# A change to a kernel

A Trainium2 kernel in Tile for eight cores. Each change is traced through the code before it is run; then its result is given, and at the end why.

## The inputs

From the reference program:

~~~python
kernel_name = 'mk_hybrid_d1_jaxref_r8_64d692'
~~~

The reference program's inputs, by name, type and shape, before any split over the cores:

~~~text
L0_attn_a_x: bfloat16 [16, 256, 128]
L0_attn_a_wq: bfloat16 [128, 128]
L0_attn_a_bq: bfloat16 [128]
L0_attn_a_wk: bfloat16 [128, 128]
L0_attn_a_bk: bfloat16 [128]
L0_attn_a_wv: bfloat16 [128, 128]
L0_attn_a_bv: bfloat16 [128]
L0_attn_a_wo: bfloat16 [128, 128]
L0_attn_a_bo: bfloat16 [128]
L0_attn_b_W_qkv: bfloat16 [128, 384]
L0_attn_b_b_qkv: bfloat16 [384]
L0_attn_b_W_proj: bfloat16 [128, 128]
L0_attn_b_b_proj: bfloat16 [128]
L0_ffn_Wr: bfloat16 [128, 8]
L0_ffn_Wg: bfloat16 [8, 128, 512]
L0_ffn_Wu: bfloat16 [8, 128, 512]
L0_ffn_Wd: bfloat16 [8, 512, 128]
~~~

## The kernel

This version passes the check below.

~~~python
import math
import numpy as np
import ml_dtypes
from contextlib import ExitStack
from concourse import mybir
import concourse.bass as bass
import concourse.tile as tile
F32 = mybir.dt.float32
BF = mybir.dt.bfloat16
ALU = mybir.AluOpType
ACTF = mybir.ActivationFunctionType
AX = mybir.AxisListType
ALL = ("core_a", "core_b", "hbm")
DEPTH_SCALE = 1.0 / math.sqrt(12)
SAFE = 60.0
CAP = 128
def input_shard_spec():
    return {"L0_attn_a_x": (ALL, None, None)}
def kernel(tc, ins, outs):
    nc = tc.nc
    out = outs[0]
    x_in = ins["L0_attn_a_x"]
    V, S, T, G = nc.vector, nc.scalar, nc.tensor, nc.gpsimd
    st = ExitStack()
    with st:
        cst = st.enter_context(tc.tile_pool(name="cst", bufs=1))
        wk = st.enter_context(tc.tile_pool(name="wk", bufs=2))
        ps = st.enter_context(tc.tile_pool(name="ps", bufs=1, space=bass.MemoryType.PSUM))
        def psum(shape, dt, tag, name):
            return ps.tile(shape, dt, tag=tag, bufs={"s": 4, "po": 1, "m": 2, "y": 1}[tag], name=name)
        def after(a, b):
            tc.add_manual_dep(a.ins, b.ins.name,
                              mybir.DependencyInfo(mybir.DependencyClass.NoSync, mybir.DependencyReason.DATA),
                              reason="order")
        x_nat = cst.tile([128, 4, 128], BF, name="x_nat")
        for b in range(2):
            nc.sync.dma_start(x_nat[:, 2 * b:2 * b + 2, :], x_in[b, :, :].rearrange("(t p) c -> p t c", p=128))
        wA = cst.tile([128, 4, 128], BF, name="wA")
        kk = np.arange(128)
        tri = (kk[:, None] <= kk[None, :]).astype(np.float32)
        c_bf = np.concatenate([
            np.eye(128), tri, tri, np.ones((128, 128)), np.tile(np.arange(1, 129)[None, :], (128, 1)),
        ], axis=1).astype(ml_dtypes.bfloat16)
        c_bd = nc.inline_tensor(c_bf, name="c_bf")
        cb = cst.tile([128, 640], BF, name="cb")
        nc.scalar.dma_start(cb[:], c_bd[:, :])
        ident = cb[:, 0:128]
        triU = cb[:, 128:256]
        tri2 = cb[:, 128:384]
        ones = cb[0:1, 384:512]
        onesm = cb[:, 384:512]
        iota = cb[:, 512:640]
        for i, n in enumerate(("wq", "wk", "wv")):
            (nc.sync if i < 1 else nc.scalar).dma_start(wA[:, i, :], ins["L0_attn_a_" + n][:, :])
        bqk = cst.tile([128, 4], BF, name="bqk")
        for i, n in enumerate(("bq", "bk")):
            nc.sync.dma_start(bqk[:, i:i + 1], ins["L0_attn_a_" + n][:].rearrange("(c o) -> c o", o=1))
        c_f = np.zeros((128, 4 + 128 + 128), np.float32)
        for r in range(4):
            c_f[kk // 8 % 4 == r, r] = 1.0
        c_f[:, 4:132] = kk[:, None] // 8 == kk[None, :] // 8
        c_f[:, 132:260] = np.eye(128)
        c_fd = nc.inline_tensor(c_f, name="c_f")
        cf = cst.tile([128, 260], F32, name="cf")
        nc.scalar.dma_start(cf[:], c_fd[:, :])
        mskf = cf[:, 0:4]
        blkf = cf[:, 4:132]
        identf = cf[:, 132:260]
        brow = cst.tile([1, 4, 128], BF, name="brow")
        nc.sync.dma_start(brow[:, 0, :], ins["L0_attn_a_bv"][:].rearrange("(o c) -> o c", o=1))
        nc.scalar.dma_start(wA[:, 3, :], ins["L0_attn_a_wo"][:, :])
        nc.sync.dma_start(brow[:, 1, :], ins["L0_attn_a_bo"][:].rearrange("(o c) -> o c", o=1))
        x_prm = cst.tile([128, 2, 256], BF, name="x_prm")
        nc.sync.dma_start(x_prm[:], x_in[:, :, :].rearrange("b (p u) c -> p b (u c)", u=2))
        wr = cst.tile([128, 8], BF, name="wr")
        nc.sync.dma_start(wr[:], ins["L0_ffn_Wr"][:, :])
        wg = cst.tile([128, 8, 512], BF, name="wg")
        wu = cst.tile([128, 8, 512], BF, name="wu")
        wd = cst.tile([128, 8, 4, 128], BF, name="wd")
        for e in range(8):
            nc.sync.dma_start(wg[:, e, :], ins["L0_ffn_Wg"][e, :, :])
            nc.sync.dma_start(wu[:, e, :], ins["L0_ffn_Wu"][e, :, :])
            nc.sync.dma_start(wd[:, e, :, :], ins["L0_ffn_Wd"][e, :, :].rearrange("(p j) c -> p j c", j=4))
        wB = cst.tile([128, 384], BF, name="wB")
        nc.sync.dma_start(wB[:], ins["L0_attn_b_W_qkv"][:, :])
        wp = cst.tile([128, 128], BF, name="wp")
        nc.sync.dma_start(wp[:], ins["L0_attn_b_W_proj"][:, :])
        bqkvb = ins["L0_attn_b_b_qkv"]
        nc.sync.dma_start(bqk[:, 2:4], bqkvb[0:256].rearrange("(i c) -> c i", c=128))
        nc.sync.dma_start(brow[:, 2, :], bqkvb[256:384].rearrange("(o c) -> o c", o=1))
        nc.sync.dma_start(brow[:, 3, :], ins["L0_attn_b_b_proj"][:].rearrange("(o c) -> o c", o=1))
        onesf = cst.tile([1, 128], F32, name="onesf")
        V.memset(onesf[:], 1.0)
        mhalf = cst.tile([128, 4], F32, name="mhalf")
        V.memset(mhalf[:], -0.5)
        vaug = cst.tile([128, 4, 16, 9], BF, name="vaug")
        big8 = cst.tile([128, 4, 8], F32, name="big8")
        V.memset(big8[:], 3.0e38)
        okf = cst.tile([128, 8], F32, name="okf")
        res = cst.tile([128, 2, 256], F32, name="res")
        bqs = cst.tile([128, 1], F32, name="bqs")
        V.tensor_scalar(bqs[:], bqk[:, 0:1], 1.0 / math.sqrt(8.0), None, ALU.mult)
        PTs = [cst.tile([128, 16, 512], BF, name="PT%d" % b) for b in range(2)]
        def layernorm(src):
            st6 = wk.tile([128, 2, 6], F32, tag="st6", name="st6")
            mv = wk.tile([128, 2, 2], F32, tag="mv", name="mv")
            for i in range(2):
                V.bn_stats(st6[:, i, :], src[:, i, :])
            for i in range(2):
                V.bn_aggr(mv[:, i, :], st6[:, i, :])
            ve = wk.tile([128, 2], F32, tag="ve", name="ve")
            V.tensor_scalar_add(ve[:], mv[:, :, 1], 1e-5)
            rs = wk.tile([128, 2], F32, tag="rs", name="rs")
            G.tensor_tensor(rs[:], ve[:], mhalf[:, 0:2], ALU.pow)
            xn = wk.tile([128, 2, 128], BF, tag="xn", name="xn")
            for i in range(2):
                V.tensor_scalar(xn[:, i, :], src[:, i, :], mv[:, i, 0:1], rs[:, i:i + 1], ALU.subtract, ALU.mult)
            pt = psum([128, 2, 128], BF, "m", "pt")
            for i in range(2):
                T.transpose(pt[:, i, :], xn[:, i, :], ident)
            xT = wk.tile([128, 256], BF, tag="xT", name="xT")
            V.tensor_copy(xT[:], pt[:].rearrange("p n c -> p (n c)"))
            return xn, xT
        C = [dict(), dict()]
        def prep(b, kind):
            c = C[b]
            if kind == "a":
                xn, xT = layernorm(x_nat[:, 2 * b:2 * b + 2, :])
                Wq, Wk, Wv, Wout = (wA[:, i, :] for i in range(4))
                bq, bk = bqk[:, 0:1], bqk[:, 1:2]
                bv, bo = brow[:, 0, :], brow[:, 1, :]
            else:
                xn, xT = layernorm(res[:, b, :].rearrange("p (u c) -> p u c", u=2))
                Wq, Wk, Wv, Wout = wB[:, 0:128], wB[:, 128:256], wB[:, 256:384], wp[:]
                bq, bk = bqk[:, 2:3], bqk[:, 3:4]
                bv, bo = brow[:, 2, :], brow[:, 3, :]
            c["Wout"], c["bo"], c["xT"], c["Wv"], c["bv"] = Wout, bo, xT, Wv, bv
            yield
            pq = psum([128, 2, 256], F32, "m", "pq")
            T.matmul(pq[:, 1, :], Wk, xT[:], start=True, stop=True)
            T.matmul(pq[:, 0, :], Wq, xT[:], start=True, stop=True)
            qk = wk.tile([128, 2, 256], BF, tag="qk", name="qk")
            k4 = wk.tile([128, 4, 256], BF, tag="k4", name="k4")
            c["qk"], c["k4"] = qk, k4
            V.tensor_scalar(qk[:, 1, :], pq[:, 1, :], bk, None, ALU.add)
            qT = qk[:, 0, :]
            if kind == "a":
                S.activation(qT, pq[:, 0, :], ACTF.Identity, bias=bqs[:], scale=1.0 / math.sqrt(8.0))
            else:
                q32 = wk.tile([128, 256], F32, tag="q32", name="q32")
                V.tensor_scalar(q32[:], pq[:, 0, :], bq, None, ALU.add)
                sq = wk.tile([128, 256], F32, tag="sq", name="sq")
                fr = wk.tile([128, 3], F32, tag="fr", name="fr")
                V.tensor_tensor_reduce(sq[:], q32[:], q32[:], 1.0, 0.0, ALU.mult, ALU.add, fr[:, 0:1])
                V.tensor_reduce(fr[:, 2:3], xT[:], AX.X, ALU.add, apply_absolute_value=True)
                V.tensor_tensor_reduce(sq[:], qk[:, 1, :], qk[:, 1, :], 1.0, 0.0, ALU.mult, ALU.add, fr[:, 1:2])
                pf = psum([128, 512], F32, "m", "pf")
                T.matmul(pf[:, 0:2], blkf, fr[:, 0:2], start=True, stop=True)
                T.matmul(pf[0:1, 128:256], fr[:, 2:3], identf, start=True, stop=True)
                im = wk.tile([1, 2], F32, tag="im", name="im")
                V.reduce_max(im[:, 0:1], pf[0:1, 128:256], axis=AX.X)
                V.tensor_scalar(im[:, 1:2], im[:, 0:1], im[:, 0:1], 0.25, ALU.mult, ALU.mult)
                T.matmul(pf[:, 256:257], onesf[:], im[:, 1:2], start=True, stop=True)
                fs = wk.tile([128, 5], F32, tag="fs", name="fs")
                V.tensor_copy(fs[:, 0:2], pf[:, 0:2])
                V.tensor_scalar(fs[:, 2:3], pf[:, 256:257], fs[:, 0:1], None, ALU.mult)
                G.tensor_tensor(fs[:, 3:4], fs[:, 2:3], mhalf[:, 0:1], ALU.pow)
                V.tensor_scalar(qT, q32[:], fs[:, 3:4], None, ALU.mult)
                V.tensor_scalar(okf[:, 4 + b:5 + b], pf[:, 256:257], SAFE * SAFE, fs[:, 1:2], ALU.mult, ALU.is_ge)
            yield
            for r in range(4):
                V.tensor_scalar(k4[:, r, :], qk[:, 1, :], mskf[:, r:r + 1], None, ALU.mult)
            yield
        def vproj(b, kind):
            c = C[b]
            xT, Wv, bv = c["xT"], c["Wv"], c["bv"]
            pv = psum([128, 2, 128], F32, "m", "pv")
            for i in range(2):
                T.matmul(pv[:, i, :], xT[:, i * 128:(i + 1) * 128], Wv, start=True, stop=False)
                T.matmul(pv[:, i, :], ones, bv, start=False, stop=True)
            for i in range(2):
                V.tensor_copy(vaug[:, 2 * b + i, :, 0:8], pv[:, i, :].rearrange("p (h d) -> p h d", d=8))
            yield
        def scores(b, kind):
            c = C[b]
            k4, qT, PT = c["k4"], c["qk"][:, 0, :], PTs[b]
            c["exps"] = []
            for r in range(4):
                for g in range(4):
                    h = 4 * g + r
                    rows = slice(32 * g, 32 * g + 32)
                    p2 = psum([128, 512], F32, "s", "p2")
                    o = 128 if kind == "a" else 0
                    T.matmul(p2[:, o:256], k4[rows, r, 128:256], qT[rows, o:256], start=True, stop=True)
                    T.matmul(p2[:, 256:512], k4[rows, r, 0:128], qT[rows, :], start=True, stop=True)
                    c["exps"].append(S.activation(PT[:, h, o:512], p2[:, o:512], ACTF.Exp))
                if kind == "a":
                    d = PT[:].rearrange("p (g r) c -> p g r c", r=4)[:, :, r, 128:384]
                    V.tensor_tensor(d, d, tri2.unsqueeze(1).to_broadcast([128, 4, 256]), ALU.mult)
                yield
        def pv(b, kind):
            c, PT = C[b], PTs[b]
            po = psum([128, 2, 16, 9], F32, "po", "po")
            c["po"] = po
            for r in range(4):
                for g in range(4):
                    h = 4 * g + r
                    for u in range(2):
                        for kt in range(2):
                            blk = PT[:, h, 256 * (1 - kt):256 * (2 - kt)]
                            if kind == "a":
                                lh = blk.rearrange("p (c w) -> p c w", w=2)[:, :, u]
                            else:
                                lh = blk[:, u * 128:(u + 1) * 128]
                            T.matmul(po[:, u, h, :], lh, vaug[:, 2 * b + kt, h, :], start=(kt == 0), stop=(kt == 1))
                yield
        def fin(b, kind):
            c = C[b]
            po = c["po"]
            rd = wk.tile([128, 2, 16], F32, tag="rd", name="rd")
            V.reciprocal(rd[:], po[:, :, :, 8])
            on = wk.tile([128, 2, 16, 8], BF, tag="on", name="on")
            V.tensor_tensor(on[:], po[:, :, :, 0:8], rd[:].unsqueeze(3).to_broadcast([128, 2, 16, 8]), ALU.mult)
            pa = psum([128, 2, 128], BF, "m", "pa")
            for u in range(2):
                T.transpose(pa[:, u, :], on[:, u].rearrange("p h d -> p (h d)"), ident)
            aT = wk.tile([128, 2, 128], BF, tag="aT", name="aT")
            V.tensor_copy(aT[:], pa[:])
            pr = psum([128, 2, 128], F32, "m", "pr")
            for u in range(2):
                T.matmul(pr[:, u, :], aT[:, u, :], c["Wout"], start=True, stop=False)
                T.matmul(pr[:, u, :], ones, c["bo"], start=False, stop=True)
            src = x_prm if kind == "a" else res
            V.tensor_tensor(res[:, b, :], src[:, b, :], pr[:].rearrange("p u c -> p (u c)"), ALU.add)
            yield
        def bound_a(b):
            qk = C[b]["qk"]
            mq = wk.tile([128, 3], F32, tag="mq", name="mq")
            V.tensor_reduce(mq[:, 0:2].unsqueeze(2), qk[:], AX.X, ALU.max, apply_absolute_value=True)
            V.tensor_tensor(mq[:, 2:3], mq[:, 0:1], mq[:, 1:2], ALU.mult)
            pm = psum([128, 1], F32, "m", "pmx")
            T.matmul(pm[:], blkf, mq[:, 2:3], start=True, stop=True)
            V.tensor_scalar(okf[:, b:b + 1], pm[:], SAFE, None, ALU.is_le)
            yield
        def route(b, fi):
            c = C[b]
            xn, xT = layernorm(res[:, b, :].rearrange("p (u c) -> p u c", u=2))
            yield
            pl = psum([128, 2, 8], F32, "m", "pl")
            for t in range(2):
                T.matmul(pl[:, t, :], xT[:, t * 128:(t + 1) * 128], wr[:], start=True, stop=True)
            lg = wk.tile([128, 2, 8], F32, tag="lg", name="lg")
            V.tensor_copy(lg[:], pl[:])
            t8 = wk.tile([128, 2, 8], F32, tag="t8", name="t8")
            for t in range(2):
                V.max(t8[:, t, :], lg[:, t, :])
            bb = big8[:, 2 * b:2 * b + 2, :]
            V.tensor_copy(bb[:, :, 0:2], t8[:, :, 0:2])
            lr = wk.tile([128, 2, 8], F32, tag="lr", name="lr")
            for t in range(2):
                V.match_replace(lr[:, t, :], bb[:, t, :], lg[:, t, :], -3.0e38)
            sel = wk.tile([128, 2, 8], BF, tag="sel", name="sel")
            V.tensor_tensor(sel[:], lr[:], lg[:], ALU.not_equal)
            yield
            pp = psum([128, 2, 8], F32, "m", "pp")
            T.matmul(pp[:, 0, :], triU, sel[:, 0, :], start=True, stop=True)
            T.matmul(pp[:, 1, :], onesm, sel[:, 0, :], start=True, stop=False)
            T.matmul(pp[:, 1, :], triU, sel[:, 1, :], start=False, stop=True)
            pm = wk.tile([128, 2, 8], F32, tag="pm", name="pm")
            V.tensor_tensor(pm[:], pp[:], sel[:], ALU.mult)
            GG = wk.tile([128, 2, 8, 128], BF, tag="GG", name="GG")
            xg = wk.tile([128, 8, 128], BF, tag="xg", name="xg")
            ST = wk.tile([128, 8, 256], BF, tag="ST", name="ST")
            gt = wk.tile([128, 8], F32, tag="gt", name="gt")
            c["rt"] = (xg, ST, gt)
            for hf in range(2):
                es = slice(4 * hf, 4 * hf + 4)
                for e in range(4 * hf, 4 * hf + 4):
                    for t in range(2):
                        V.tensor_scalar(GG[:, t, e, :], iota, pm[:, t, e:e + 1], None, ALU.is_equal)
                px = psum([128, 4, 128], F32, "m", "px")
                for t in range(2):
                    T.matmul(px[:], xn[:, t, :], GG[:, t, es, :], start=(t == 0), stop=(t == 1))
                S.copy(xg[:, es, :], px[:])
                yield
            sm = wk.tile([128, 2], F32, tag="sm", name="sm")
            V.tensor_reduce(sm[:].unsqueeze(2), t8[:, :, 0:2], AX.X, ALU.add)
            ld = wk.tile([128, 2, 8], F32, tag="ld", name="ld")
            V.scalar_tensor_tensor(ld[:], lg[:], 2.0, sm[:].unsqueeze(2).to_broadcast([128, 2, 8]), ALU.mult, ALU.subtract)
            th = wk.tile([128, 2, 8], F32, tag="th", name="th")
            S.activation(th[:], ld[:], ACTF.Tanh, scale=0.5)
            cw = wk.tile([128, 2, 8], BF, tag="cw", name="cw")
            V.scalar_tensor_tensor(cw[:], th[:], 1.0, sel[:], ALU.add, ALU.mult)
            pg = psum([128, 8], F32, "m", "pgt")
            for e in range(8):
                for t in range(2):
                    T.matmul(pg[:, e:e + 1], GG[:, t, e, :], cw[:, t, e:e + 1], start=(t == 0), stop=(t == 1))
            V.tensor_scalar(gt[:], pg[:], 0.5 * DEPTH_SCALE, None, ALU.mult)
            for hf in range(2):
                es = slice(4 * hf, 4 * hf + 4)
                pS = psum([128, 4, 2, 128], BF, "m", "pS")
                for e in range(4):
                    for t in range(2):
                        T.transpose(pS[:, e, t, :], GG[:, t, 4 * hf + e, :], ident)
                S.copy(ST[:, es, :], pS[:].rearrange("p e t c -> p e (t c)"))
                yield
            mx = wk.tile([128, 1], F32, tag="mxp", name="mxp")
            V.tensor_reduce(mx[:], pm[:], AX.XY, ALU.max)
            k = (2 if fi == 0 else 6) + b
            V.tensor_scalar(okf[:, k:k + 1], mx[:], float(CAP), None, ALU.is_le)
            yield
        def experts(b, dst):
            c = C[b]
            xg, ST, gt = c["rt"]
            py = psum([128, 2, 128], F32, "y", "py")
            c["silus"] = []
            for e in range(8):
                pg = psum([128, 4, 128], F32, "s", "pg")
                pu = psum([128, 4, 128], F32, "s", "pu")
                for j in range(4):
                    T.matmul(pg[:, j, :], wg[:, e, j::4], xg[:, e, :], start=True, stop=True)
                for j in range(4):
                    T.matmul(pu[:, j, :], wu[:, e, j::4], xg[:, e, :], start=True, stop=True)
                sg = wk.tile([128, 4, 128], BF, tag="sg", bufs=3, name="sg")
                c["silus"].append(S.activation(sg[:], pg[:], ACTF.Silu))
                hh = wk.tile([128, 4, 128], BF, tag="hh", bufs=3, name="hh")
                V.tensor_tensor(hh[:], sg[:], pu[:], ALU.mult)
                pe = psum([128, 128], F32, "po", "pe")
                for j in range(4):
                    T.matmul(pe[:], hh[:, j, :], wd[:, e, j, :], start=(j == 0), stop=(j == 3))
                yb = wk.tile([128, 128], BF, tag="yb", bufs=3, name="yb")
                S.activation(yb[:], pe[:], ACTF.Copy, scale=gt[:, e:e + 1])
                for u in range(2):
                    T.matmul(py[:, u, :], ST[:, e, u * 128:(u + 1) * 128], yb[:], start=(e == 0 and u == 0), stop=(e == 7), skip_group_check=True)
                yield
            V.tensor_tensor(dst[:, b, :], res[:, b, :], py[:].rearrange("p u c -> p (u c)"), ALU.add)
            yield
        def run(*gens):
            for g in gens:
                for _ in g:
                    pass
        def chain(*gens):
            for g in gens:
                yield from g
        def zeros(b):
            G.memset(vaug[:, 2 * b:2 * b + 2, :, 8:9], 1.0)
            G.memset(PTs[b][:, :, 0:128], 0.0)
            yield
        def step(*gens):
            for g in gens:
                next(g, None)
        mine = cst.tile([128, 2, 256], BF, name="mine")
        lastsilu = None
        for fi, kind in enumerate("ab"):
            sc0, sc1 = scores(0, kind), scores(1, kind)
            p0, p1 = pv(0, kind), pv(1, kind)
            if kind == "a":
                run(prep(0, kind))
                q1 = prep(1, kind)
                side = chain(vproj(0, kind), zeros(0), q1, vproj(1, kind), zeros(1))
            else:
                q1 = None
                side = chain(prep(1, kind), vproj(1, kind))
            step(sc0, side, side, side, sc0, side, p0, side, sc0, side, p0, side, sc0, p0)
            run(side)
            step(sc1, p0, p0)
            if lastsilu is not None:
                after(C[0]["exps"][0], lastsilu)
            after(C[1]["exps"][0], C[0]["exps"][-1])
            r0 = chain(fin(0, kind), route(0, fi))
            step(r0, r0, sc1, p1, r0, r0, sc1, p1, r0, r0, sc1, p1, r0, r0)
            lastexp = C[1]["exps"][-1]
            dst = res if fi == 0 else mine
            x0 = experts(0, dst)
            r1 = chain(p1, fin(1, kind), route(1, fi))
            step(r1, r1, x0, r1, x0, r1)
            run(r0)
            for _ in range(8):
                step(r1, x0)
            run(r1, x0)
            after(C[0]["silus"][0], lastexp)
            x1 = experts(1, dst)
            if kind == "a":
                side = chain(prep(0, "b"), vproj(0, "b"), bound_a(0), bound_a(1))
            else:
                side = iter(())
            step(x1)
            for _ in range(9):
                step(x1, side)
            run(x1, side)
            after(C[1]["silus"][0], C[0]["silus"][-1])
            lastsilu = C[1]["silus"][-1]
        every = cst.tile([128, 8, 512], BF, name="every")
        with tc.collective(replica_groups=[list(range(8))], shared_outs=[every[:]], sems=1) as cc:
            (recv,) = cc.sems
            cc.remote_dma_broadcast_einops(every[:], mine[:].rearrange("p b c -> p (b c)"), remote_sem=recv, repeat="R p f -> S p R f")
            cc.wait_inc(recv, 16, acquire=[every[:]])
        nc.sync.dma_start(out[:, :, :].rearrange("(r b) (p u) c -> p r b (u c)", b=2, u=2),
                          every[:].rearrange("p r (b f) -> p r b f", b=2))
~~~

## The check

Each version is built for the chip and then run in the instruction-level simulator with its race detector on. The run must end, and the outputs must be finite and agree with the reference within bounds. A version can fail by a data race, a semaphore race, a deadlock, NaN or inf, wrong values, a read of memory that it has not written, or a refusal by the build. The simulator fills memory that was never written with NaN and refuses most reads of bytes that still belong to an earlier tile. Tile gives a tile its slot at its first write; tiles of one tag take their slots in the order in which the code first writes them, while other ready work may be reordered; a deadlock over slots is found when the kernel is built.

## Change 1, to the kernel above

~~~diff
--- before.py
+++ after.py
@@ -47,7 +47,6 @@
         ident = cb[:, 0:128]
         triU = cb[:, 128:256]
         tri2 = cb[:, 128:384]
-        ones = cb[0:1, 384:512]
         onesm = cb[:, 384:512]
         iota = cb[:, 512:640]
         for i, n in enumerate(("wq", "wk", "wv")):
@@ -66,10 +65,12 @@
         mskf = cf[:, 0:4]
         blkf = cf[:, 4:132]
         identf = cf[:, 132:260]
-        brow = cst.tile([1, 4, 128], BF, name="brow")
-        nc.sync.dma_start(brow[:, 0, :], ins["L0_attn_a_bv"][:].rearrange("(o c) -> o c", o=1))
+        bbc = cst.tile([128, 4, 128], BF, name="bbc")
+        def bload(i, ap):
+            nc.sync.dma_start(bbc[:, i, :], ap.rearrange("(o c) -> o c", o=1).to_broadcast([128, 128]))
+        bload(0, ins["L0_attn_a_bv"][:])
         nc.scalar.dma_start(wA[:, 3, :], ins["L0_attn_a_wo"][:, :])
-        nc.sync.dma_start(brow[:, 1, :], ins["L0_attn_a_bo"][:].rearrange("(o c) -> o c", o=1))
+        bload(1, ins["L0_attn_a_bo"][:])
         x_prm = cst.tile([128, 2, 256], BF, name="x_prm")
         nc.sync.dma_start(x_prm[:], x_in[:, :, :].rearrange("b (p u) c -> p b (u c)", u=2))
         wr = cst.tile([128, 8], BF, name="wr")
@@ -87,16 +88,19 @@
         nc.sync.dma_start(wp[:], ins["L0_attn_b_W_proj"][:, :])
         bqkvb = ins["L0_attn_b_b_qkv"]
         nc.sync.dma_start(bqk[:, 2:4], bqkvb[0:256].rearrange("(i c) -> c i", c=128))
-        nc.sync.dma_start(brow[:, 2, :], bqkvb[256:384].rearrange("(o c) -> o c", o=1))
-        nc.sync.dma_start(brow[:, 3, :], ins["L0_attn_b_b_proj"][:].rearrange("(o c) -> o c", o=1))
+        bload(2, bqkvb[256:384])
+        bload(3, ins["L0_attn_b_b_proj"][:])
         onesf = cst.tile([1, 128], F32, name="onesf")
         V.memset(onesf[:], 1.0)
         mhalf = cst.tile([128, 4], F32, name="mhalf")
         V.memset(mhalf[:], -0.5)
         vaug = cst.tile([128, 4, 16, 9], BF, name="vaug")
-        big8 = cst.tile([128, 4, 8], F32, name="big8")
-        V.memset(big8[:], 3.0e38)
+        dumi = cst.tile([128, 4], F32, name="dumi")
+        V.memset(dumi[:], 0.0)
+        resb = cst.tile([128, 2, 256], F32, name="resb")
+        okt = cst.tile([128, 8], F32, name="okt")
         okf = cst.tile([128, 8], F32, name="okf")
+        V.memset(okt[:], 1.0)
         res = cst.tile([128, 2, 256], F32, name="res")
         bqs = cst.tile([128, 1], F32, name="bqs")
         V.tensor_scalar(bqs[:], bqk[:, 0:1], 1.0 / math.sqrt(8.0), None, ALU.mult)
@@ -122,19 +126,25 @@
             V.tensor_copy(xT[:], pt[:].rearrange("p n c -> p (n c)"))
             return xn, xT
         C = [dict(), dict()]
+        def addb(b, kind):
+            src = x_prm if kind == "a" else res
+            i = 1 if kind == "a" else 3
+            V.tensor_tensor(resb[:, b, :].rearrange("p (u c) -> p u c", u=2), src[:, b, :].rearrange("p (u c) -> p u c", u=2),
+                            bbc[:, i, :].unsqueeze(1).to_broadcast([128, 2, 128]), ALU.add)
+            yield
         def prep(b, kind):
             c = C[b]
             if kind == "a":
                 xn, xT = layernorm(x_nat[:, 2 * b:2 * b + 2, :])
                 Wq, Wk, Wv, Wout = (wA[:, i, :] for i in range(4))
                 bq, bk = bqk[:, 0:1], bqk[:, 1:2]
-                bv, bo = brow[:, 0, :], brow[:, 1, :]
+                bv = bbc[:, 0, :]
             else:
                 xn, xT = layernorm(res[:, b, :].rearrange("p (u c) -> p u c", u=2))
                 Wq, Wk, Wv, Wout = wB[:, 0:128], wB[:, 128:256], wB[:, 256:384], wp[:]
                 bq, bk = bqk[:, 2:3], bqk[:, 3:4]
-                bv, bo = brow[:, 2, :], brow[:, 3, :]
-            c["Wout"], c["bo"], c["xT"], c["Wv"], c["bv"] = Wout, bo, xT, Wv, bv
+                bv = bbc[:, 2, :]
+            c["Wout"], c["xT"], c["Wv"], c["bv"] = Wout, xT, Wv, bv
             yield
             pq = psum([128, 2, 256], F32, "m", "pq")
             T.matmul(pq[:, 1, :], Wk, xT[:], start=True, stop=True)
@@ -176,10 +186,9 @@
             xT, Wv, bv = c["xT"], c["Wv"], c["bv"]
             pv = psum([128, 2, 128], F32, "m", "pv")
             for i in range(2):
-                T.matmul(pv[:, i, :], xT[:, i * 128:(i + 1) * 128], Wv, start=True, stop=False)
-                T.matmul(pv[:, i, :], ones, bv, start=False, stop=True)
-            for i in range(2):
-                V.tensor_copy(vaug[:, 2 * b + i, :, 0:8], pv[:, i, :].rearrange("p (h d) -> p h d", d=8))
+                T.matmul(pv[:, i, :], xT[:, i * 128:(i + 1) * 128], Wv, start=True, stop=True)
+            V.tensor_tensor(vaug[:, 2 * b:2 * b + 2, :, 0:8], pv[:].rearrange("p t (h d) -> p t h d", d=8),
+                            bv.rearrange("p (h d) -> p h d", d=8).unsqueeze(1).to_broadcast([128, 2, 16, 8]), ALU.add)
             yield
         def scores(b, kind):
             c = C[b]
@@ -195,8 +204,9 @@
                     T.matmul(p2[:, 256:512], k4[rows, r, 0:128], qT[rows, :], start=True, stop=True)
                     c["exps"].append(S.activation(PT[:, h, o:512], p2[:, o:512], ACTF.Exp))
                 if kind == "a":
+                    eng = V if b == 0 else G
                     d = PT[:].rearrange("p (g r) c -> p g r c", r=4)[:, :, r, 128:384]
-                    V.tensor_tensor(d, d, tri2.unsqueeze(1).to_broadcast([128, 4, 256]), ALU.mult)
+                    eng.tensor_tensor(d, d, tri2.unsqueeze(1).to_broadcast([128, 4, 256]), ALU.mult)
                 yield
         def pv(b, kind):
             c, PT = C[b], PTs[b]
@@ -228,10 +238,8 @@
             V.tensor_copy(aT[:], pa[:])
             pr = psum([128, 2, 128], F32, "m", "pr")
             for u in range(2):
-                T.matmul(pr[:, u, :], aT[:, u, :], c["Wout"], start=True, stop=False)
-                T.matmul(pr[:, u, :], ones, c["bo"], start=False, stop=True)
-            src = x_prm if kind == "a" else res
-            V.tensor_tensor(res[:, b, :], src[:, b, :], pr[:].rearrange("p u c -> p (u c)"), ALU.add)
+                T.matmul(pr[:, u, :], aT[:, u, :], c["Wout"], start=True, stop=True)
+            V.tensor_tensor(res[:, b, :], resb[:, b, :], pr[:].rearrange("p u c -> p (u c)"), ALU.add)
             yield
         def bound_a(b):
             qk = C[b]["qk"]
@@ -244,51 +252,65 @@
             yield
         def route(b, fi):
             c = C[b]
-            xn, xT = layernorm(res[:, b, :].rearrange("p (u c) -> p u c", u=2))
-            yield
+            src = res[:, b, :].rearrange("p (u c) -> p u c", u=2)
+            st6 = wk.tile([128, 2, 6], F32, tag="st6", name="st6")
+            mv = wk.tile([128, 2, 2], F32, tag="mv", name="mv")
+            xc = wk.tile([128, 2, 128], BF, tag="xc", name="xc")
+            pt = psum([128, 2, 128], BF, "m", "pt")
+            for i in range(2):
+                V.bn_stats(st6[:, i, :], src[:, i, :])
+                V.bn_aggr(mv[:, i, :], st6[:, i, :])
+                V.tensor_scalar(xc[:, i, :], src[:, i, :], mv[:, i, 0:1], None, ALU.subtract)
+                T.transpose(pt[:, i, :], xc[:, i, :], ident)
+            xT = wk.tile([128, 256], BF, tag="xT", name="xT")
+            V.tensor_copy(xT[:], pt[:].rearrange("p n c -> p (n c)"))
+            yield
+            ve = wk.tile([128, 2], F32, tag="ve", name="ve")
+            V.tensor_scalar_add(ve[:], mv[:, :, 1], 1e-5)
+            rs = wk.tile([128, 2], F32, tag="rs", name="rs")
+            G.tensor_tensor(rs[:], ve[:], mhalf[:, 0:2], ALU.pow)
             pl = psum([128, 2, 8], F32, "m", "pl")
             for t in range(2):
                 T.matmul(pl[:, t, :], xT[:, t * 128:(t + 1) * 128], wr[:], start=True, stop=True)
-            lg = wk.tile([128, 2, 8], F32, tag="lg", name="lg")
-            V.tensor_copy(lg[:], pl[:])
             t8 = wk.tile([128, 2, 8], F32, tag="t8", name="t8")
             for t in range(2):
-                V.max(t8[:, t, :], lg[:, t, :])
-            bb = big8[:, 2 * b:2 * b + 2, :]
-            V.tensor_copy(bb[:, :, 0:2], t8[:, :, 0:2])
-            lr = wk.tile([128, 2, 8], F32, tag="lr", name="lr")
-            for t in range(2):
-                V.match_replace(lr[:, t, :], bb[:, t, :], lg[:, t, :], -3.0e38)
+                V.max(t8[:, t, :], pl[:, t, :])
             sel = wk.tile([128, 2, 8], BF, tag="sel", name="sel")
-            V.tensor_tensor(sel[:], lr[:], lg[:], ALU.not_equal)
-            yield
+            V.tensor_tensor(sel[:], pl[:], t8[:, :, 1:2].to_broadcast([128, 2, 8]), ALU.is_ge)
             pp = psum([128, 2, 8], F32, "m", "pp")
             T.matmul(pp[:, 0, :], triU, sel[:, 0, :], start=True, stop=True)
             T.matmul(pp[:, 1, :], onesm, sel[:, 0, :], start=True, stop=False)
             T.matmul(pp[:, 1, :], triU, sel[:, 1, :], start=False, stop=True)
+            xn = wk.tile([128, 2, 128], BF, tag="xn", name="xn")
+            for i in range(2):
+                V.tensor_scalar(xn[:, i, :], xc[:, i, :], rs[:, i:i + 1], None, ALU.mult)
             pm = wk.tile([128, 2, 8], F32, tag="pm", name="pm")
             V.tensor_tensor(pm[:], pp[:], sel[:], ALU.mult)
+            sm = wk.tile([128, 2, 1], F32, tag="sm", name="sm")
+            V.tensor_tensor(sm[:], t8[:, :, 0:1], t8[:, :, 1:2], ALU.add)
+            ld = wk.tile([128, 2, 8], F32, tag="ld", name="ld")
+            V.scalar_tensor_tensor(ld[:], pl[:], 2.0, sm[:].to_broadcast([128, 2, 8]), ALU.mult, ALU.subtract)
+            yield
             GG = wk.tile([128, 2, 8, 128], BF, tag="GG", name="GG")
             xg = wk.tile([128, 8, 128], BF, tag="xg", name="xg")
             ST = wk.tile([128, 8, 256], BF, tag="ST", name="ST")
             gt = wk.tile([128, 8], F32, tag="gt", name="gt")
             c["rt"] = (xg, ST, gt)
-            for hf in range(2):
-                es = slice(4 * hf, 4 * hf + 4)
-                for e in range(4 * hf, 4 * hf + 4):
+            for es in (slice(0, 2), slice(2, 4), slice(4, 8)):
+                n = es.stop - es.start
+                for e in range(es.start, es.stop):
                     for t in range(2):
                         V.tensor_scalar(GG[:, t, e, :], iota, pm[:, t, e:e + 1], None, ALU.is_equal)
-                px = psum([128, 4, 128], F32, "m", "px")
+                px = psum([128, n, 128], F32, "m", "px")
                 for t in range(2):
                     T.matmul(px[:], xn[:, t, :], GG[:, t, es, :], start=(t == 0), stop=(t == 1))
                 S.copy(xg[:, es, :], px[:])
                 yield
-            sm = wk.tile([128, 2], F32, tag="sm", name="sm")
-            V.tensor_reduce(sm[:].unsqueeze(2), t8[:, :, 0:2], AX.X, ALU.add)
-            ld = wk.tile([128, 2, 8], F32, tag="ld", name="ld")
-            V.scalar_tensor_tensor(ld[:], lg[:], 2.0, sm[:].unsqueeze(2).to_broadcast([128, 2, 8]), ALU.mult, ALU.subtract)
             th = wk.tile([128, 2, 8], F32, tag="th", name="th")
-            S.activation(th[:], ld[:], ACTF.Tanh, scale=0.5)
+            hr = wk.tile([128, 2], F32, tag="hr", name="hr")
+            V.tensor_scalar(hr[:], rs[:], 0.5, None, ALU.mult)
+            for t in range(2):
+                S.activation(th[:, t, :], ld[:, t, :], ACTF.Tanh, scale=hr[:, t:t + 1])
             cw = wk.tile([128, 2, 8], BF, tag="cw", name="cw")
             V.scalar_tensor_tensor(cw[:], th[:], 1.0, sel[:], ALU.add, ALU.mult)
             pg = psum([128, 8], F32, "m", "pgt")
@@ -296,6 +318,7 @@
                 for t in range(2):
                     T.matmul(pg[:, e:e + 1], GG[:, t, e, :], cw[:, t, e:e + 1], start=(t == 0), stop=(t == 1))
             V.tensor_scalar(gt[:], pg[:], 0.5 * DEPTH_SCALE, None, ALU.mult)
+            yield
             for hf in range(2):
                 es = slice(4 * hf, 4 * hf + 4)
                 pS = psum([128, 4, 2, 128], BF, "m", "pS")
@@ -304,10 +327,13 @@
                         T.transpose(pS[:, e, t, :], GG[:, t, 4 * hf + e, :], ident)
                 S.copy(ST[:, es, :], pS[:].rearrange("p e t c -> p e (t c)"))
                 yield
-            mx = wk.tile([128, 1], F32, tag="mxp", name="mxp")
-            V.tensor_reduce(mx[:], pm[:], AX.XY, ALU.max)
+            mx = wk.tile([128, 4], F32, tag="mxp", name="mxp")
+            V.tensor_reduce(mx[:, 0:1], pm[:], AX.XY, ALU.max)
+            V.tensor_reduce(mx[:, 1:3].unsqueeze(2), sel[:], AX.X, ALU.add)
+            V.tensor_tensor(mx[:, 3:4], mx[:, 1:2], mx[:, 2:3], ALU.max)
             k = (2 if fi == 0 else 6) + b
-            V.tensor_scalar(okf[:, k:k + 1], mx[:], float(CAP), None, ALU.is_le)
+            V.tensor_scalar(okf[:, k:k + 1], mx[:, 0:1], float(CAP), None, ALU.is_le)
+            V.tensor_scalar(okt[:, k - 2:k - 1], mx[:, 3:4], 2.0, None, ALU.is_le)
             yield
         def experts(b, dst):
             c = C[b]
@@ -325,6 +351,8 @@
                 c["silus"].append(S.activation(sg[:], pg[:], ACTF.Silu))
                 hh = wk.tile([128, 4, 128], BF, tag="hh", bufs=3, name="hh")
                 V.tensor_tensor(hh[:], sg[:], pu[:], ALU.mult)
+                if e == 0:
+                    yield
                 pe = psum([128, 128], F32, "po", "pe")
                 for j in range(4):
                     T.matmul(pe[:], hh[:, j, :], wd[:, e, j, :], start=(j == 0), stop=(j == 3))
@@ -343,7 +371,7 @@
             for g in gens:
                 yield from g
         def zeros(b):
-            G.memset(vaug[:, 2 * b:2 * b + 2, :, 8:9], 1.0)
+            V.memset(vaug[:, 2 * b:2 * b + 2, :, 8:9], 1.0)
             G.memset(PTs[b][:, :, 0:128], 0.0)
             yield
         def step(*gens):
@@ -356,32 +384,32 @@
             p0, p1 = pv(0, kind), pv(1, kind)
             if kind == "a":
                 run(prep(0, kind))
-                q1 = prep(1, kind)
-                side = chain(vproj(0, kind), zeros(0), q1, vproj(1, kind), zeros(1))
+                side = chain(vproj(0, kind), zeros(0), prep(1, kind), vproj(1, kind), zeros(1), addb(0, "a"), addb(1, "a"))
             else:
-                q1 = None
-                side = chain(prep(1, kind), vproj(1, kind))
+                side = chain(prep(1, kind), vproj(1, kind), addb(1, "b"))
             step(sc0, side, side, side, sc0, side, p0, side, sc0, side, p0, side, sc0, p0)
             run(side)
-            step(sc1, p0, p0)
+            step(p0, p0)
+            r0 = chain(fin(0, kind), route(0, fi))
+            step(r0, sc1, p1, r0, r0, sc1, p1, r0, r0, sc1, p1, r0, sc1)
             if lastsilu is not None:
                 after(C[0]["exps"][0], lastsilu)
             after(C[1]["exps"][0], C[0]["exps"][-1])
-            r0 = chain(fin(0, kind), route(0, fi))
-            step(r0, r0, sc1, p1, r0, r0, sc1, p1, r0, r0, sc1, p1, r0, r0)
             lastexp = C[1]["exps"][-1]
+            dummy = S.activation(dumi[:, 1:2], dumi[:, 0:1], ACTF.Silu)
+            after(dummy, lastexp)
             dst = res if fi == 0 else mine
             x0 = experts(0, dst)
             r1 = chain(p1, fin(1, kind), route(1, fi))
-            step(r1, r1, x0, r1, x0, r1)
+            step(r1, r1, x0, r0, r1, r0, r1, r0)
             run(r0)
             for _ in range(8):
                 step(r1, x0)
             run(r1, x0)
-            after(C[0]["silus"][0], lastexp)
+            after(C[0]["silus"][0], dummy)
             x1 = experts(1, dst)
             if kind == "a":
-                side = chain(prep(0, "b"), vproj(0, "b"), bound_a(0), bound_a(1))
+                side = chain(prep(0, "b"), vproj(0, "b"), addb(0, "b"), bound_a(0), bound_a(1))
             else:
                 side = iter(())
             step(x1)
~~~

### Trace

1. The diff in order.
- `ones` and `brow` go. `bbc` [128,4,128] BF arrives, filled by four `bload` broadcast DMAs.
- `big8` goes; `dumi`, `resb`, `okt` arrive, and `okt` and `dumi` are memset.
- `addb` writes `resb[:, b, :]` from `x_prm` or `res` plus `bbc` rows 1 or 3.
- `prep` drops `bo`. `vproj` becomes one matmul per half plus one add into `vaug`.
- `scores` masks batch 1 on GpSimd. `fin` adds `resb`.
- `route` transposes centred `xc`, reads logits from PSUM `pl`, selects with `is_ge`, scales Tanh by `hr`, and splits `px` into 2, 2 and 4 experts.
- `experts` gains a yield at e == 0. `zeros` memsets the ones column on VectorE.
- The driver's steps are reordered, and a dummy Silu is added.

2. Removed names. The uses of `ones` were in `vproj` and `fin`, and both lines are replaced. `brow`, `c["bo"]`, `big8`, `lg`, `lr` and `q1` have no printed reader left. `onesm` stays, and `pp` uses it. No dangling name.

3. `bload`: is the source legal? `[1,128]` is broadcast to `[128,128]` with step 0 on the source, and the Trainium skill allows a DMA source to repeat. The destination rows `bbc[:, i, :]` are disjoint, 256 bytes per partition. There is no cast, since the passing code moved the same vectors over the same queue into BF. Rows 0 to 3 are all written before any instruction that reads them.

4. `vproj`. The `vaug` output has shape [128,2,16,8] with steps 144, 9, 1, so its first two dims merge. `pv` is contiguous, and the bias has steps 0, 8, 1. At worst that is three free dims, within a three-dim tensor_tensor pattern. One operand is in PSUM and one in SBUF. Each half of `pv` has its own start=True matmul with no later accumulation, so the second half clearing bits in the bank loses nothing. Column 8 comes from `zeros`. Trips of `side`: 1 vproj(0), 2 zeros(0), 3 to 5 prep(1), 6 vproj(1), 7 zeros(1), then two `addb`. The first `p0` comes after four sides, so the ones and the zeroed PT[0] are written. `run(side)` finishes before `sc1` or `p1`.

5. `resb`: is it written before `fin` reads it? For kind a both `addb` calls sit in `side`, drained by `run(side)` before `r0` exists. For kind b, `addb(0, "b")` is in the side chain beside x1, after `run(r1, x0)` wrote `res[:, 0, :]`. `addb(1, "b")` is in the next iteration, after x1 wrote `res[:, 1, :]`. The kind-a readers of `resb` are earlier in the program, so the write-after-read is tracked. Values: x + bo + projection, as before.

6. GpSimd masking. `eng.tensor_tensor(d, d, tri2...)` touches only SBUF, in place, partition by partition, so no Q7 core reads another core's rows. In each driver round `sc1` precedes `p1`, so the masked columns 128:384 for that r exist before the matmuls of that r.

7. Does the logits algebra hold? `xc = src - mean`, and `pl` is xc·Wr, which is the old logit divided by the positive per-token `rs`. Top-2 order is unchanged. `t8[:, :, 1:2]` comes from the same `pl` values, so `is_ge` takes exactly two unless there is an exact tie. `ld = 2*pl - (t1+t2)`, and `th = tanh(0.5*rs*ld)`, with `hr[:, t:t+1]` as a per-partition scale. For the first expert this is tanh((l1-l2)/2), so 0.5(1+th) is the same gate as before. `xn = xc*rs` has one extra bf16 rounding; `xT` still has one bf16 rounding. Router rounding is of the same size as in the old code, so a near tie could flip either way. That is a small residual numeric risk.

8. Operands in `route`. `V.max` reads 8 elements of PSUM. `sel` and `ld` each read one PSUM tensor and one SBUF tensor, as does `pm`. `G.tensor_tensor(rs...)` reads SBUF only. `mx[:, 1:3].unsqueeze(2)` is [128,2,1], the sum of `sel` into F32. `okt` indices k-2 are 0, 1, 4, 5. All are legal.

9. PSUM tag "m" with two slots: does `pl` living longer block anything? In its segment the order is `pl`, `pp`, then `ld` reads `pl` for the last time, then yield. No third "m" tile is first written in between. `pp` needs `sel`, and `sel` needs only `pl` and `t8`. `xn` waits on `rs` from GpSimd, which depends on `mv` alone. `pt`, `px`, `pgt`, `pS`, `pa`, `pr` are all written and read inside one segment. No cycle.

10. Generator counts. `r0` has fin 1, route yields: xT, ld, es0, es1, es2, gt, ST0, ST1, end; ten in all. The long step gives r0 1+2+2+1 = 6, so fin through es2: all of `xg` is written. `sc1` runs four times and `p1` three. `C[1]["exps"]` has 16 entries before `[-1]` is taken.
Then `step(r1, r1, x0, r0, r1, r0, r1, r0)`: r1 does the fourth p1 and fin(1); x0 runs e = 0 up to the new yield, reading `xg` and weights only. r0 then writes `gt`, ST0 and ST1, and `run(r0)` ends it. x0's second step reads `gt` and `ST` afterwards. The new yield is what keeps that read behind its write.

11. Tag "po", one slot. po(0) is last read in fin(0), the first entry of the long step, before `p1` first writes po(1). po(1) is last read in fin(1), before x0's first `pe`. Order holds. Tag "y": x1's `py` follows x0's final add. Tag "s": `pg` and `pu` of e = 0 are consumed before the yield.

12. wk tags with two slots. Route 0's `rs` lives until `hr` (r0 step 7), `sel` and `pm` until step 10. Route 1 supplies the second slot of each, and the next user (prep(0, "b") or the next route 0) comes after `run(r0)` and `run(r1, x0)`. `mv`, `xT` and `xc` behave alike. No third tile precedes the first one's last read.

13. Manual edges. exps[0] of batch 1 after the last of batch 0, `dummy` after `lastexp`, silus[0] after `dummy`, exps of kind b after `lastsilu`: each points from earlier to later code. `dumi` column 0 is memset before `dummy` reads it. Tanh may fall beside Silu, which is not a matter of correctness.

14. SBUF growth is about 2 KiB for `resb` and 1 KiB for `xc`. `bbc` takes the bytes per partition that `brow` did, and the printed tiles sum to well under the limit.

15. Weighing. No certain fault was found. The riskiest new access is x0's start ahead of `gt` and `ST`; the `if e == 0: yield` with the r0 steps before `run(r0)` closes it. The remaining doubt is rounding in the router and the three-free-dim `vaug` add. The forecast is a pass.

Verdict before the run: it passes the check (chance of passing: 86 in 100).

### Result

The version passed the check.

## Why change 1 passed

A near version read memory that it had not written, or went out of bounds:

~~~text
concourse.bass_interp.WorkerFailure: Worker process crashed during simulation: 1 (exit code 1), 2 (exit code 1), 3 (exit code 1), 4 (exit code 1), 5 (exit code 1), 6 (exit code 1), 7 (exit code 1), 8 (exit code 1)
Worker 1 raised RuntimeError: Attempt to read data for sbuf tensor gt_502 (id: 65) accessed memory that's uninitialized
(The other workers' errors are in this exception's `raised`, and on stderr.)
~~~

From that version to this one:

~~~diff
--- before.py
+++ after.py
@@ -101,4 +101,5 @@
         okt = cst.tile([128, 8], F32, name="okt")
         okf = cst.tile([128, 8], F32, name="okf")
+        V.memset(okt[:], 1.0)
         res = cst.tile([128, 2, 256], F32, name="res")
         bqs = cst.tile([128, 1], F32, name="bqs")
@@ -351,4 +352,6 @@
                 hh = wk.tile([128, 4, 128], BF, tag="hh", bufs=3, name="hh")
                 V.tensor_tensor(hh[:], sg[:], pu[:], ALU.mult)
+                if e == 0:
+                    yield
                 pe = psum([128, 128], F32, "po", "pe")
                 for j in range(4):
@@ -399,5 +402,5 @@
             x0 = experts(0, dst)
             r1 = chain(p1, fin(1, kind), route(1, fi))
-            step(r1, r1, x0, r0, r1, x0, r0, r1, r0, r0)
+            step(r1, r1, x0, r0, r1, r0, r1, r0)
             run(r0)
             for _ in range(8):
~~~

The place most easily broken is the start of `experts(0, dst)` while `route(0, fi)` is unfinished. The long step advances `r0` six times, through `fin` and the last `xg` copy. `gt` is written in the seventh segment, and the two halves of `ST` in the eighth and ninth.

In the near version x0's first trip ran on past `hh` to `S.activation(yb[:], pe[:], ACTF.Copy, scale=gt[:, e:e + 1])`, before any `r0` step had written `gt`. The message names `gt_502` as uninitialized. It names no instruction, but that activation is the only reader of `gt` in the code.

Two lines keep this version right. `if e == 0: yield` stops x0 after `hh`, having read `xg` and weights but neither `gt` nor `ST`. In `step(r1, r1, x0, r0, r1, r0, r1, r0)` the second x0 is gone, and three `r0` trips write `gt`, `ST` half 0 and `ST` half 1. `run(r0)` ends the chain before x0 resumes. With the yield but the old step order, x0 would resume after one `r0`: `gt` written, `ST` not (not run).

The rule comes from the message and the code: a read like this one of `gt` must be issued after a write of those bytes in program order. Tile tracks only accesses already traced. `V.memset(okt[:], 1.0)` does not touch `gt`.

The trace in hindsight. Step 10 decided it. Its recount holds: ten `r0` trips in all, six in the long step, three in the next, one in `run(r0)`, with `gt` and `ST` written in trips seven to nine. It credits the yield with keeping the `gt` and `ST` read behind the write, and step 15 rightly adds the `r0` steps before `run(r0)`.

The pass settles, for the simulated inputs, the doubts left open in step 7 (router rounding) and step 15 (the `vaug` add with its broadcast bias). It settles neither on a chip.

To carry over. When generators are interleaved by hand and a consumer is started before its producer generator ends, count the producer's yields up to each write and check that every consumer segment reads only what earlier trips wrote.
